# A change to a kernel

A Trainium2 kernel in Tile for eight cores. Each change is traced through the code before it is run; then its result is given, and at the end why.

## The inputs

From the reference program:

~~~python
kernel_name = 'mk_xattn_ffn_d2_seqx_r8_c8e7ea'
~~~

The reference program's inputs, by name, type and shape, before any split over the cores:

~~~text
x: bfloat16 [8, 128, 256]
ctx_2048: bfloat16 [8, 128, 256]
L0_xattn_ssm_kernel: bfloat16 [16, 256]
L0_xattn_D: bfloat16 [16]
L0_ffn_Wr: bfloat16 [256, 8]
L0_ffn_Wg: bfloat16 [8, 256, 256]
L0_ffn_Wu: bfloat16 [8, 256, 256]
L0_ffn_Wd: bfloat16 [8, 256, 256]
L1_xattn_theta_w: bfloat16 [64, 128]
L1_xattn_theta_b: bfloat16 [64]
L1_xattn_phi_w: bfloat16 [64, 128]
L1_xattn_phi_b: bfloat16 [64]
L1_xattn_g_w: bfloat16 [64, 128]
L1_xattn_g_b: bfloat16 [64]
L1_xattn_ln_gamma: bfloat16 [64, 256]
L1_xattn_ln_beta: bfloat16 [64, 256]
L1_xattn_out_w: bfloat16 [128, 64]
L1_xattn_out_b: bfloat16 [128]
L1_ffn_gate_w: bfloat16 [32, 256]
L1_ffn_w11: bfloat16 [32, 128, 256]
L1_ffn_w33: bfloat16 [32, 128, 256]
L1_ffn_w22: bfloat16 [32, 256, 128]
L1_ffn_sw1: bfloat16 [256, 256]
L1_ffn_sw2: bfloat16 [256, 256]
L1_ffn_sw3: bfloat16 [256, 256]
~~~

## The kernel

This version passes the check below.

~~~python
from concourse import mybir
import concourse.bass as bass
from concourse.kernels.custom_comms import mesh
A = mybir.ActivationFunctionType
O = mybir.AluOpType
X = mybir.AxisListType.X
BF = mybir.dt.bfloat16
HF = mybir.dt.float16
F32 = mybir.dt.float32
G = [list(range(8))]
S8 = ("core_a", "core_b", "hbm")
def input_shard_spec():
    r = {n: (S8, None, None) for n in ("x", "ctx_2048", "L1_ffn_w11", "L1_ffn_w33", "L1_ffn_w22")}
    for n in ("L1_ffn_sw1", "L1_ffn_sw3", "L1_ffn_sw2"):
        r[n] = (S8, None)
    return r
def kernel(tc, ins, outs):
    nc = tc.nc
    E = mybir.EngineType
    with tc.tile_pool(name="sb", bufs=1) as sb, tc.tile_pool(name="wk", bufs=2) as wk, tc.tile_pool(
        name="ps", bufs=2, space=bass.MemoryType.PSUM
    ) as ps, tc.tile_pool(name="acc", bufs=1, space=bass.MemoryType.PSUM) as accp, tc.tile_pool(
        name="dr", bufs=1, space=bass.MemoryType.DRAM
    ) as dr:
        wallA = sb.tile([128, 8, 4, 4, 128], BF, name="wallA")
        wallB = sb.tile([128, 8, 4, 256], BF, name="wallB")
        wallS = sb.tile([128, 8, 2, 96], BF, name="wallS")
        every = sb.tile([128, 8, 256], BF, name="every")
        with tc.collective(
            replica_groups=G, shared_outs=[wallA[:], wallB[:], wallS[:], every[:]], sems=6
        ) as co, tc.manual_schedule(engines={E.PE, E.Activation, E.Pool, E.DVE, E.SP}):
            body(tc, ins, outs, sb, wk, ps, accp, dr, wallA, wallB, wallS, every, co)
W1 = 4
W3 = (6, 2, 1, 2, 6, 6)
def body(tc, ins, outs, sb, wk, ps, accp, dr, wallA, wallB, wallS, every, co):
    nc = tc.nc
    V, S, P, T = nc.vector, nc.scalar, nc.gpsimd, nc.tensor
    ld = nc.sync.dma_start
    cnt = [0]
    def mtile(shape, dt, tag="m"):
        cnt[0] += 1
        return ps.tile(shape, dt, name=f"pm{cnt[0]}", tag=tag)
    def sbt(name, shape, dt):
        return sb.tile(shape, dt, name=name)
    ssm = ins["L0_xattn_ssm_kernel"]
    pad = dr.tile([1, 384], BF, name="pad")
    zr = sbt("zr", [1, 128], BF)
    V.memset(zr[:], 0.0)
    nc.scalar.dma_start(pad[:, 128:384], ssm[0:1, :])
    nc.scalar.dma_start(pad[:, 0:128], zr[:])
    ctx = sbt("ctx", [128, 256], BF)
    ld(ctx[:], ins["ctx_2048"][0])
    x0 = sbt("x0", [128, 256], BF)
    ld(x0[:], ins["x"][0])
    TT = sbt("TT", [128, 16, 256], BF)
    s_ap, p_ap = ssm[:, :], pad[:, :]
    for lo, hi in ((1, 4), (4, 8), (8, 12), (12, 16)):
        src = bass.AP(s_ap.tensor, s_ap.offset + lo * 256 - 127, [[1, 128], [256, hi - lo], [1, 256]])
        ld(TT[:, lo:hi, :], src)
    ld(TT[:, 0, :], bass.AP(p_ap.tensor, p_ap.offset + 1, [[1, 128], [1, 256]]))
    raw = {}
    for n in ("w11", "w33", "w22"):
        raw[n] = sbt("raw" + n, [128, 4 * 256], BF)
    for n in ("w11", "w33"):
        ld(raw[n][:].rearrange("p (e d) -> p e d", e=4), ins["L1_ffn_" + n].rearrange("e i d -> i e d"))
    wr = sbt("wr", [128, 2, 8], BF)
    ld(wr[:], ins["L0_ffn_Wr"].rearrange("(c p) e -> p c e", p=128))
    Wg, Wu, Wd = (sbt(n, [128, 8, 2, 256], BF) for n in ("Wg", "Wu", "Wd"))
    shst = sbt("shst", [128, 256], BF)
    thph = sbt("thph", [128, 128], BF)
    small = [(shst[k * 32 : k * 32 + 32, :], ins["L1_ffn_" + n][:, :]) for k, n in enumerate(("sw1", "sw3", "sw2", "gate_w"))]
    small += [(thph[k * 64 : k * 64 + 64, :], ins["L1_xattn_" + n][:, :]) for k, n in enumerate(("theta_w", "phi_w"))]
    for half in range(2):
        for t, n in ((Wg, "L0_ffn_Wg"), (Wu, "L0_ffn_Wu"), (Wd, "L0_ffn_Wd")):
            ld(t[:, half * 4 : half * 4 + 4], ins[n][half * 4 : half * 4 + 4].rearrange("e (c p) i -> p e c i", p=128))
            if half == 0:
                for _ in range(2):
                    ld(*small.pop(0))
    ld(
        raw["w22"][:].rearrange("p (e c i) -> p e c i", e=4, c=2),
        ins["L1_ffn_w22"].rearrange("e (c p) i -> p e c i", p=128),
    )
    ident = sbt("ident", [128, 128], BF)
    P.memset(ident[:], 1.0)
    P.affine_select(ident[:], ident[:], pattern=[[-1, 128]], compare_op=O.is_equal, fill=0.0, base=0, channel_multiplier=1)
    msk = sbt("msk", [128, 128], BF)
    P.memset(msk[:], 1.0)
    P.affine_select(msk[:], msk[:], pattern=[[1, 128]], compare_op=O.is_ge, fill=0.0, base=-127, channel_multiplier=1)
    Dc = sbt("Dc", [128, 1], BF)
    P.dma_start(Dc[:], ins["L0_xattn_D"][:].unsqueeze(1).to_broadcast([16, 8]))
    bd = sbt("bd", [128, 16, 8], BF)
    P.memset(bd[:], 1.0)
    P.affine_select(bd[:], bd[:], pattern=[[-8, 16], [0, 8]], compare_op=O.is_ge, fill=0.0, base=0, channel_multiplier=1)
    P.affine_select(bd[:], bd[:], pattern=[[8, 16], [0, 8]], compare_op=O.is_ge, fill=0.0, base=7, channel_multiplier=-1)
    mhalf = sbt("mhalf", [128, 1], F32)
    V.memset(mhalf[:], -0.5)
    fz = sbt("fz", [128, 512], BF)
    V.memset(fz[:], 0.5)
    onesr = sbt("onesr", [128, 256], BF)
    V.memset(onesr[:], 1.0)
    def warm(t, n):
        for _ in range(n):
            T.matmul(t[:], fz[:, 0:128], fz[:], start=True, stop=True, skip_group_check=True)
    onesF = sbt("onesF", [128, 64], F32)
    V.memset(onesF[:], 1.0 / 128.0)
    dmy = sbt("dmy", [128, 4], F32)
    S.activation(dmy[:, 0:1], mhalf[:], A.Silu)
    identh = sbt("identh", [128, 128], HF)
    V.tensor_copy(identh[:], ident[:])
    ident256 = sbt("ident256", [128, 128], BF)
    V.tensor_scalar(ident256[:], ident[:], 256.0, None, op0=O.mult)
    identF = sbt("identF", [128, 128], F32)
    V.tensor_copy(identF[:], ident[:])
    ident16 = sbt("ident16", [128, 128], BF)
    V.tensor_scalar(ident16[:], ident[:], 16.0, None, op0=O.mult)
    def lnstats(src, k):
        st = sbt(f"st{k}", [128, 6], F32)
        V.bn_stats(st[:], src)
        mv = sbt(f"mv{k}", [128, 2], F32)
        V.bn_aggr(mv[:], st[:])
        rs = sbt(f"rs{k}", [128, 1], F32)
        V.tensor_scalar(mv[:, 1:2], mv[:, 1:2], 1e-5, None, op0=O.add)
        P.tensor_tensor(rs[:], mv[:, 1:2], mhalf[:], op=O.pow)
        return mv, rs
    def center(src, mv, k):
        xc = sbt(f"xc{k}", [128, 256], HF)
        V.tensor_scalar(xc[:], src, mv[:, 0:1], None, op0=O.subtract)
        return xc
    def normT(xc, rs, k):
        dgr = sbt(f"dgr{k}", [128, 128], HF)
        V.tensor_scalar(dgr[:], identh[:], rs[:], None, op0=O.mult)
        d = [sbt(f"xnT{k}{c}", [128, 128], HF) for c in range(2)]
        for c in range(2):
            pt = mtile([128, 128], F32)
            T.matmul(pt[:], xc[:, c * 128 : (c + 1) * 128], dgr[:], start=True, stop=True)
            (V.tensor_copy if c == 0 else S.copy)(d[c][:], pt[:])
        return d
    def transpose2(src, name, copy):
        pt = mtile([128, 2, 128], HF)
        for c in range(2):
            T.transpose(pt[:, c, :], src[:, c * 128 : (c + 1) * 128], identh[:])
        d = sbt(name, [128, 2, 128], HF)
        copy(d[:], pt[:])
        return d
    wt = accp.tile([128, 512], F32, name="wt", tag="acc2")
    warm(wt, 3)
    crev = sbt("crev", [128, 2, 128], BF)
    V.tensor_copy(crev[:, 0, :], ctx[:, 127::-1])
    V.tensor_copy(crev[:, 1, :], ctx[:, 255:127:-1])
    ctp = mtile([128, 2, 128], F32)
    for c in range(2):
        T.matmul(ctp[:, c, :], crev[:, c, :], ident[:], start=True, stop=True)
    ctxT = sbt("ctxT", [128, 2, 128], HF)
    S.mul(ctxT[:], ctp[:], 0.25)
    q = sbt("q", [128, 256], HF)
    kv = [sbt(f"kv{c}", [128, 16, 8, 8], HF) for c in range(2)]
    def mkkv(e, c, hf):
        cc = ctxT[:, c, hf * 64 : hf * 64 + 64].rearrange("p (h i) -> p h i", i=8)
        e.tensor_tensor(
            kv[c][:, hf * 8 : hf * 8 + 8],
            cc.unsqueeze(3).to_broadcast([128, 8, 8, 8]),
            cc.unsqueeze(2).to_broadcast([128, 8, 8, 8]),
            op=O.mult,
        )
    def mask(e, k):
        lo = max(1, k * 4)
        hi = k * 4 + 4
        e.tensor_tensor(
            TT[:, lo:hi, 0:128], TT[:, lo:hi, 0:128], msk[:].unsqueeze(1).to_broadcast([128, hi - lo, 128]), op=O.mult
        )
    mkkv(P, 1, 1)
    st0 = sbt("st0", [128, 6], F32)
    V.bn_stats(st0[:], x0[:])
    mkkv(V, 0, 0)
    mv0 = sbt("mv0", [128, 2], F32)
    V.bn_aggr(mv0[:], st0[:])
    V.tensor_scalar(mv0[:, 1:2], mv0[:, 1:2], 1e-5, 256.0, op0=O.add, op1=O.mult)
    rq = sbt("rq", [128, 1], F32)
    P.tensor_tensor(rq[:], mv0[:, 1:2], mhalf[:], op=O.pow)
    mkkv(V, 1, 0)
    bdD = sbt("bdD", [128, 128], BF)
    V.tensor_scalar(bdD[:], bd[:].rearrange("p a b -> p (a b)"), Dc[:], None, op0=O.mult)
    V.tensor_scalar(q[:], x0[:], mv0[:, 0:1], rq[:], op0=O.subtract, op1=O.mult)
    mkkv(P, 0, 1)
    for k in range(4):
        mask(V, k)
    wq = sbt("wq", [128, 256], HF)
    P.tensor_tensor(wq[:], ctx[:], q[:], op=O.mult)
    warm(wt, 6)
    qT = transpose2(q, "qT", S.copy)
    x1p = accp.tile([128, 256], F32, name="x1p", tag="acc")
    T.matmul(x1p[:], ident[:], x0[:], start=True, stop=False, skip_group_check=True)
    prod = sbt("prod", [128, 2, 8, 16, 8], HF)
    for hf in range(2):
        for lc in range(2):
            yt = mtile([128, 8, 8, 8], F32, tag="g" if lc == 0 else "u")
            for h in (1, 2, 3, 4, 5, 6, 7, 0):
                hh = hf * 8 + h
                o = yt[:, h].rearrange("p i j -> p (i j)")
                r0 = kv[0][:, hh].rearrange("p i j -> p (i j)")
                r1 = kv[1][:, hh].rearrange("p i j -> p (i j)")
                if lc == 0:
                    T.matmul(o, TT[:, hh, 0:128], r0, start=True, stop=True)
                else:
                    T.matmul(o, TT[:, hh, 128:256], r0, start=True, stop=False)
                    T.matmul(o, TT[:, hh, 0:128], r1, start=False, stop=True)
            qv = qT[:, lc, hf * 64 : hf * 64 + 64].rearrange("p (h i) -> p h i", i=8)
            V.tensor_tensor(
                prod[:, lc, :, hf * 8 : hf * 8 + 8, :].rearrange("p i h j -> p h i j"),
                yt[:],
                qv.unsqueeze(3).to_broadcast([128, 8, 8, 8]),
                op=O.mult,
            )
    dps = mtile([128, 256], F32)
    T.matmul(dps[:], bdD[:], wq[:], start=True, stop=True)
    dsb = sbt("dsb", [128, 256], HF)
    S.copy(dsb[:], dps[:])
    dt_ = sbt("dt_", [128, 256], HF)
    P.tensor_tensor(dt_[:], dsb[:], ctx[:], op=O.mult)
    gwn = sbt("gwn", [64, 128], BF)
    P.dma_start(gwn[:], ins["L1_xattn_g_w"][:, :])
    outw = sbt("outw", [128, 64], BF)
    P.dma_start(outw[:], ins["L1_xattn_out_w"][:, :])
    sm = {}
    for n, r in (("theta_b", 64), ("phi_b", 64)):
        sm[n] = sbt(n, [r, 1], BF)
        P.dma_start(sm[n][:], ins["L1_xattn_" + n][:].unsqueeze(1))
    ownA = sbt("ownA", [128, 4, 4, 128], BF)
    ownB = sbt("ownB", [128, 4, 256], BF)
    def owntr(hf):
        pt = mtile([128, 2, 4, 128], BF)
        for k in range(2):
            for w in range(2):
                for dc in range(2):
                    o = (hf * 2 + k) * 256 + dc * 128
                    T.transpose(pt[:, k, w * 2 + dc, :], raw[("w11", "w33")[w]][:, o : o + 128], ident[:])
        S.copy(ownA[:, hf * 2 : hf * 2 + 2], pt[:])
    owntr(0)
    for lc in range(2):
        if lc == 1:
            T.matmul(x1p[:], ident16[:], dt_[:], start=False, stop=False, skip_group_check=True)
        for i in range(8):
            T.matmul(
                x1p[:, lc * 128 : lc * 128 + 128],
                prod[:, lc, i].rearrange("p h j -> p (h j)"),
                ident256[:],
                start=False,
                stop=(i == 7),
                skip_group_check=True,
            )
    x1 = sbt("x1", [128, 256], F32)
    mv1, rs1 = lnstats(x1p[:], 1)
    outbr, gbr = sbt("outbr", [1, 128], BF), sbt("gbr", [1, 64], BF)
    P.dma_start(outbr[:], ins["L1_xattn_out_b"][:].unsqueeze(0))
    P.dma_start(gbr[:], ins["L1_xattn_g_b"][:].unsqueeze(0))
    gamma, beta = sbt("gamma", [64, 256], BF), sbt("beta", [64, 256], BF)
    P.dma_start(gamma[:], ins["L1_xattn_ln_gamma"][:, :])
    P.dma_start(beta[:], ins["L1_xattn_ln_beta"][:, :])
    xc1 = center(x1p[:], mv1, 1)
    S.copy(x1[:], x1p[:])
    owntr(1)
    warm(wt, W1)
    y0 = accp.tile([128, 256], F32, name="y0", tag="acc2")
    T.matmul(y0[:], identF[:], x1[:], start=True, stop=False)
    xn1T = normT(xc1, rs1, 1)
    def bcast(dst, src_, k, pat):
        co.remote_dma_broadcast_einops(dst, src_, remote_sem=co.sems[k], repeat=pat)
        co.wait_inc(co.sems[k], 16, acquire=[dst])
    def bcastA(k):
        bcast(wallA[:, :, 2 * k : 2 * k + 2], ownA[:, 2 * k : 2 * k + 2], k, "R p k a f -> S p R k a f")
    lp = mtile([128, 8], F32)
    for c in range(2):
        T.matmul(lp[:], xn1T[c][:], wr[:, c, :], start=(c == 0), stop=(c == 1))
    def up0(e2):
        gp = mtile([128, 2, 2, 128], F32, tag="g")
        up = mtile([128, 2, 2, 128], F32, tag="u")
        for W, pt in ((Wg, gp), (Wu, up)):
            for e in range(2):
                for c in range(2):
                    for hc in range(2):
                        T.matmul(
                            pt[:, c, e, :],
                            W[:, e2 * 2 + e, hc, c * 128 : c * 128 + 128],
                            xn1T[hc][:],
                            start=(hc == 0),
                            stop=(hc == 1),
                        )
        return gp, up
    lg = lp
    m8 = sbt("m8", [128, 8], F32)
    V.max(m8[:], lg[:])
    nb = sbt("nb", [128, 1], F32)
    V.tensor_scalar(nb[:], m8[:, 0:1], m8[:, 1:2], -0.5, op0=O.add, op1=O.mult)
    th0 = sbt("th0", [128, 8], F32)
    S.activation(th0[:], lg[:], A.Tanh, bias=nb[:])
    sel = sbt("sel", [128, 8], F32)
    V.tensor_scalar(sel[:], lg[:], m8[:, 1:2], 0.5, op0=O.is_ge, op1=O.mult)
    c0 = sbt("c0", [128, 8], HF)
    V.scalar_tensor_tensor(c0[:], th0[:], 1.0, sel[:], op0=O.add, op1=O.mult)
    cb0 = sbt("cb0", [128, 8, 128], BF)
    fl = lambda t: t[:].rearrange("p c e t -> p c (e t)")
    def silu0(gp, up):
        sg = wk.tile([128, 2, 2, 128], BF, name="sg", tag="sg")
        S.activation(sg[:], gp[:], A.Silu)
        us = wk.tile([128, 2, 2, 128], HF, name="us", tag="us")
        S.copy(us[:], up[:])
        return sg, us
    def act0(e2, sg, us):
        cbv = cb0[:, e2 * 2 : e2 * 2 + 2, :].rearrange("p e t -> p (e t)").unsqueeze(1).to_broadcast([128, 2, 256])
        V.tensor_scalar(sg[:], sg[:], 7.0, -7.0, op0=O.min, op1=O.max)
        hu = wk.tile([128, 2, 2, 128], BF, name="hu", tag="hu")
        V.tensor_tensor(hu[:], sg[:], us[:], op=O.mult)
        hc_ = wk.tile([128, 2, 2, 128], BF, name="hc_", tag="hc_")
        V.tensor_tensor(fl(hc_), fl(hu), cbv, op=O.mult)
        return hc_
    def down0(e2, hc_):
        for e in range(2):
            for c in range(2):
                T.matmul(
                    y0[:],
                    hc_[:, c, e, :],
                    Wd[:, e2 * 2 + e, c, :],
                    start=False,
                    stop=(e2 == 3 and e == 1 and c == 1),
                )
    def cbc0(qd):
        cp = mtile([128, 4, 128], F32)
        for e in range(4):
            T.matmul(cp[:, e, :], c0[:, qd * 4 + e : qd * 4 + e + 1].to_broadcast([128, 128]), ident[:], start=True, stop=True)
        S.copy(cb0[:, qd * 4 : qd * 4 + 4, :], cp[:])
    p0 = up0(0)
    sg0 = silu0(*p0)
    p1 = up0(1)
    cbc0(0)
    smp = mtile([128, 576], BF)
    T.transpose(smp[:, 0:128], thph[:], ident[:])
    T.transpose(smp[:, 128:192], gwn[:], ident[:64, :64])
    for dc in range(2):
        T.transpose(smp[:, 192 + dc * 128 : 320 + dc * 128], shst[:, dc * 128 : dc * 128 + 128], ident[:])
    T.transpose(smp[:64, 448:576], outw[:], ident[:])
    h0 = act0(0, *sg0)
    sg1 = silu0(*p1)
    p2 = up0(2)
    cbc0(1)
    ownS = sbt("ownS", [128, 2, 96], BF)
    gaT = sbt("gaT", [128, 2, 32], BF)
    shv = smp[:, 192:448].rearrange("p (a f) -> p a f", a=2)
    S.copy(ownS[:], shv[:, :, 0:96])
    bcast(wallS[:], ownS[:], 3, "R p a f -> S p R a f")
    bcastA(0)
    bcastA(1)
    down0(0, h0)
    h1 = act0(1, *sg1)
    sg2 = silu0(*p2)
    smT = sbt("smT", [128, 192], BF)
    S.copy(smT[:], smp[:, 0:192])
    outwT = sbt("outwT", [64, 128], BF)
    S.copy(outwT[:], smp[:64, 448:576])
    S.copy(gaT[:], shv[:, :, 96:128])
    p3 = up0(3)
    down0(1, h1)
    h2 = act0(2, *sg2)
    sg3 = silu0(*p3)
    S.activation(dmy[:, 1:2], mhalf[:], A.Exp)
    x3p = accp.tile([128, 256], F32, name="x3p", tag="acc")
    T.matmul(x3p[:], ident[:], ctx[:], start=True, stop=False)
    T.matmul(x3p[:], outbr[:], onesr[0:1, :], start=False, stop=False)
    thp = mtile([64, 256], F32)
    T.matmul(thp[:], smT[:, 0:64], ctx[:], start=True, stop=True)
    pt = mtile([128, 4, 256], BF, tag="g")
    for k in range(4):
        for c in range(2):
            o = k * 256 + c * 128
            T.transpose(pt[:, k, c * 128 : c * 128 + 128], raw["w22"][:, o : o + 128], ident[:])
    down0(2, h2)
    h3 = act0(3, *sg3)
    theta = sbt("theta", [64, 256], HF)
    S.activation(theta[:], thp[:], A.Identity, bias=sm["theta_b"][:])
    S.copy(ownB[:], pt[:])
    bcast(wallB[:], ownB[:], 2, "R p a f -> S p R a f")
    down0(3, h3)
    mv2, rs2 = lnstats(y0[:], 2)
    xc2 = center(y0[:], mv2, 2)
    x2 = sbt("x2", [128, 256], F32)
    S.copy(x2[:], y0[:])
    pgT = sbt("pgT", [128, 128], HF)
    V.tensor_scalar(pgT[:], smT[:, 64:192], rs2[:], None, op0=O.mult)
    wt2 = mtile([128, 512], F32)
    warm(wt2, W3[0])
    php = mtile([64, 256], F32)
    T.matmul(php[:], pgT[:, 0:64], xc2[:], start=True, stop=True)
    phi = sbt("phi", [64, 256], HF)
    V.tensor_scalar(phi[:], php[:], sm["phi_b"][:], None, op0=O.add)
    scp = mtile([128, 2, 256], F32, tag="g")
    for c in range(2):
        T.matmul(scp[:, c, :], theta[:, c * 128 : c * 128 + 128], phi[:], start=True, stop=True)
    gxp = mtile([128, 2, 64], F32)
    for c in range(2):
        T.matmul(gxp[:, c, :], xc2[:, c * 128 : c * 128 + 128], pgT[:, 64:128], start=True, stop=False)
        T.matmul(gxp[:, c, :], onesr[0:1, 0:128], gbr[:], start=False, stop=True)
    gx = sbt("gx", [128, 2, 65], HF)
    P.memset(gx[:, :, 64:65], 1.0)
    s13 = sbt("s13", [128, 2, 2, 256], BF)
    for wi in range(2):
        P.tensor_copy(
            s13[:, wi].rearrange("p a (r f) -> p r a f", f=32), wallS[:, :, :, wi * 32 : wi * 32 + 32]
        )
    S.copy(gx[:, :, 0:64], gxp[:])
    stp = mtile([128, 2, 256], F32, tag="u")
    for sc in range(2):
        T.matmul(stp[:, sc, :], phi[:, sc * 128 : sc * 128 + 128], theta[:], start=(sc == 0), stop=False, skip_group_check=True)
    wt3 = accp.tile([128, 512], F32, name="wt3", tag="acc2")
    nmx = sbt("nmx", [128, 2], BF)
    V.tensor_reduce(nmx[:], scp[:], axis=X, op=O.max, negate=True)
    pT = sbt("pT", [128, 2, 256], BF)
    for sc in range(2):
        for c in range(2):
            T.matmul(
                stp[:, sc, c * 128 : c * 128 + 128],
                nmx[:, c : c + 1].to_broadcast([128, 128]),
                ident[:],
                start=False,
                stop=True,
                skip_group_check=True,
            )
    S.activation(pT[:], stp[:], A.Exp)
    T.matmul(x3p[:], identF[:], x2[:], start=False, stop=False)
    warm(wt3, W3[1])
    ttp = mtile([128, 2, 65], F32)
    for c in range(2):
        for sc in range(2):
            T.matmul(ttp[:, c, :], pT[:, sc, c * 128 : c * 128 + 128], gx[:, sc, :], start=(sc == 0), stop=(sc == 1))
    rsm = sbt("rsm", [128, 2], F32)
    V.reciprocal(rsm[:], ttp[:, :, 64])
    tt = sbt("tt", [128, 2, 64], HF)
    S.mul(tt[:, 1, :], ttp[:, 1, 0:64], rsm[:, 1:2])
    V.tensor_scalar(tt[:, 0, :], ttp[:, 0, 0:64], rsm[:, 0:1], None, op0=O.mult)
    S.activation(dmy[:, 2:3], mhalf[:], A.Silu)
    warm(wt3, W3[2])
    tx = mtile([64, 2, 128], HF)
    for c in range(2):
        T.transpose(tx[:, c, :], tt[:, c, :], identh[:])
    tx = tx[:].rearrange("p c t -> p (c t)")
    st = sbt("lst", [128, 6], F32)
    V.bn_stats(st[:], tt[:].rearrange("p c l -> p (c l)"))
    sq = sbt("sq", [128, 2], F32)
    V.bn_aggr(sq[:], st[:])
    V.scalar_tensor_tensor(sq[:, 1:2], sq[:, 0:1], sq[:, 0:1], sq[:, 1:2], op0=O.mult, op1=O.add)
    warm(wt3, W3[3])
    mmp = mtile([64, 2], F32)
    T.matmul(mmp[:], onesF[:], sq[:], start=True, stop=True)
    warm(wt3, W3[4])
    ngm = sbt("ngm", [64, 1], F32)
    V.tensor_scalar(ngm[:], mmp[:, 0:1], -1.0, None, op0=O.mult)
    vv = sbt("vv", [64, 1], F32)
    e2 = sbt("e2", [64, 1], F32)
    V.tensor_scalar(e2[:], mmp[:, 1:2], 1e-5, None, op0=O.add)
    V.scalar_tensor_tensor(vv[:], mmp[:, 0:1], ngm[:], e2[:], op0=O.mult, op1=O.add)
    lrs = sbt("lrs", [64, 1], F32)
    P.tensor_tensor(lrs[:], vv[:], mhalf[:64, :], op=O.pow)
    z = sbt("z", [64, 256], F32)
    V.scalar_tensor_tensor(z[:], tx, ngm[:], gamma[:], op0=O.add, op1=O.mult)
    z2 = sbt("z2", [64, 256], F32)
    V.scalar_tensor_tensor(z2[:], z[:], lrs[:], beta[:], op0=O.mult, op1=O.add)
    hr = sbt("hr", [64, 256], BF)
    V.tensor_scalar(hr[:], z2[:], 0.0, None, op0=O.max)
    T.matmul(x3p[:], outwT[:], hr[:], start=False, stop=True)
    mv3, rs3 = lnstats(x3p[:], 3)
    xc3 = center(x3p[:], mv3, 3)
    x3 = sbt("x3", [128, 256], F32)
    S.copy(x3[:], x3p[:])
    warm(wt3, W3[5])
    xn3T = normT(xc3, rs3, 3)
    gtp = mtile([128, 32], F32)
    for c in range(2):
        T.matmul(gtp[:], xn3T[c][:], gaT[:, c, :], start=(c == 0), stop=(c == 1))
    gp = mtile([128, 4, 128], F32, tag="g")
    up = mtile([128, 4, 128], F32, tag="u")
    for wi, pt in ((0, gp), (1, up)):
        for e in range(2):
            for dc in range(2):
                T.matmul(
                    pt[:, e, :], s13[:, wi, dc, e * 128 : e * 128 + 128], xn3T[dc][:], start=(dc == 0), stop=(dc == 1)
                )
    th1 = sbt("th1", [128, 32], F32)
    S.activation(th1[:], gtp[:], A.Tanh, scale=0.5)
    gm = sbt("gm", [128, 8], F32)
    gv = gtp[:].rearrange("p (g k) -> p g k", k=4)
    V.tensor_reduce(gm[:], gv, axis=X, op=O.max)
    gs = sbt("gs", [128, 8], F32)
    V.max(gs[:], gm[:])
    sig = sbt("sig", [128, 32], F32)
    V.tensor_scalar(sig[:], th1[:], 0.5, 0.5, op0=O.mult, op1=O.add)
    pen = sbt("pen", [128, 8], F32)
    V.tensor_scalar(pen[:], gm[:], gs[:, 3:4], -1e30, op0=O.is_lt, op1=O.mult)
    ml = sbt("ml", [128, 32], F32)
    V.tensor_tensor(
        ml[:].rearrange("p (g k) -> p g k", k=4), gv, pen[:].unsqueeze(2).to_broadcast([128, 8, 4]), op=O.add
    )
    sgs = sbt("sgs", [128, 2, 128], BF)
    S.activation(sgs[:], gp[:, 0:2, :], A.Silu)
    t8 = sbt("t8", [128, 8], F32)
    V.max(t8[:], ml[:])
    ws = sbt("ws", [128, 32], BF)
    wsum = sbt("wsum", [128, 1], F32)
    rk = lambda t: t[:].rearrange("p (r k) -> p r k", k=4)
    V.scalar_tensor_tensor(
        ws[:].rearrange("p (k r) -> p r k", r=8), rk(ml), t8[:, 5:6], rk(sig), op0=O.is_ge, op1=O.mult, accum_out=wsum[:]
    )
    hsh = sbt("hsh", [128, 2, 128], BF)
    V.tensor_tensor(hsh[:], sgs[:], up[:, 0:2, :], op=O.mult)
    y1 = accp.tile([128, 256], F32, name="y1", tag="acc")
    hh = []
    def up1(gi):
        k, r0 = gi // 2, (gi % 2) * 4
        gp = mtile([128, 4, 128], F32, tag="g")
        up = mtile([128, 4, 128], F32, tag="u")
        for wi, pt in ((0, gp), (2, up)):
            for e in range(4):
                for dc in range(2):
                    T.matmul(pt[:, e, :], wallA[:, r0 + e, k, wi + dc, :], xn3T[dc][:], start=(dc == 0), stop=(dc == 1))
        return gp, up
    def silu1(gp):
        sg = wk.tile([128, 4, 128], BF, name="sg4", tag="sg4")
        S.activation(sg[:], gp[:], A.Silu)
        return sg
    def mul1(gi, sg, up):
        hu = sbt(f"hu4_{gi}", [128, 4, 128], BF)
        V.tensor_tensor(hu[:], sg[:], up[:], op=O.mult)
        return hu
    def cmul1(gi, hu):
        hc_ = sbt(f"hc4_{gi}", [128, 4, 128], BF)
        V.tensor_tensor(hc_[:], hu[:], cb[:, gi * 4 : gi * 4 + 4, :], op=O.mult)
        hh.append(hc_)
    def down1(gi):
        k, r0 = gi // 2, (gi % 2) * 4
        for e in range(4):
            T.matmul(y1[:], hh[gi][:, e, :], wallB[:, r0 + e, k, :], start=(gi == 0 and e == 0), stop=(gi == 7 and e == 3))
    pp = up1(0)
    sgc = silu1(pp[0])
    hus = []
    cd = dr.tile([32, 128], BF, name="cd")
    c1T = sbt("c1T", [32, 128], BF)
    cb = sbt("cb", [128, 32, 128], BF)
    for gi in range(8):
        nx = up1(gi + 1) if gi < 7 else None
        if gi == 0:
            ctp1 = mtile([32, 128], BF)
            T.transpose(ctp1[:], ws[:], ident[:])
            S.copy(c1T[:], ctp1[:])
            ld(cd[:, :], c1T[:])
            cda = cd[:, :]
            for h in range(4):
                ld(cb[:, h * 8 : h * 8 + 8, :], bass.AP(cda.tensor, cda.offset + h * 1024, [[0, 128], [128, 8], [1, 128]]))
        hus.append(mul1(gi, sgc, pp[1]))
        if gi == 0:
            rw = sbt("rw", [128, 1], F32)
            V.reciprocal(rw[:], wsum[:])
            V.tensor_scalar(rw[:], rw[:], 2.5, None, op0=O.mult)
        if gi >= 5:
            cmul1(gi - 5, hus[gi - 5])
        if nx:
            sgc = silu1(nx[0])
        pp = nx
    ysp = mtile([128, 256], F32)
    for c in range(2):
        T.matmul(ysp[:], hsh[:, c, :], wallS[:, :, c, 64:96], start=(c == 0), stop=(c == 1))
    for gi in range(8):
        if gi >= 3:
            cmul1(gi, hus[gi])
        down1(gi)
    x3s = sbt("x3s", [128, 256], F32)
    V.tensor_tensor(x3s[:], ysp[:], x3[:], op=O.add)
    x4 = sbt("x4", [128, 256], BF)
    V.scalar_tensor_tensor(x4[:], y1[:], rw[:], x3s[:], op0=O.mult, op1=O.add)
    for h in range(2):
        bcast(every[h * 64 : h * 64 + 64], x4[h * 64 : h * 64 + 64, :], 4 + h, "R p f -> S p R f")
    ov = outs[0].rearrange("b p l -> p b l")
    for h in range(2):
        ld(ov[h * 64 : h * 64 + 64], every[h * 64 : h * 64 + 64])
~~~

## The check

Each version is built for the chip and then run in the instruction-level simulator with its race detector on. The run must end, and the outputs must be finite and agree with the reference within bounds. A version can fail by a data race, a semaphore race, a deadlock, NaN or inf, wrong values, a read of memory that it has not written, or a refusal by the build. The simulator fills memory that was never written with NaN and refuses most reads of bytes that still belong to an earlier tile. Tile gives a tile its slot at its first write; tiles of one tag take their slots in the order in which the code first writes them, while other ready work may be reordered; a deadlock over slots is found when the kernel is built.

## Change 1, to the kernel above

~~~diff
--- before.py
+++ after.py
@@ -27,7 +27,7 @@
         wallS = sb.tile([128, 8, 2, 96], BF, name="wallS")
         every = sb.tile([128, 8, 256], BF, name="every")
         with tc.collective(
-            replica_groups=G, shared_outs=[wallA[:], wallB[:], wallS[:], every[:]], sems=6
+            replica_groups=G, shared_outs=[wallA[:], wallB[:], wallS[:], every[:]], sems=7
         ) as co, tc.manual_schedule(engines={E.PE, E.Activation, E.Pool, E.DVE, E.SP}):
             body(tc, ins, outs, sb, wk, ps, accp, dr, wallA, wallB, wallS, every, co)
 W1 = 4
@@ -43,26 +43,30 @@
     def sbt(name, shape, dt):
         return sb.tile(shape, dt, name=name)
     ssm = ins["L0_xattn_ssm_kernel"]
-    pad = dr.tile([1, 384], BF, name="pad")
-    zr = sbt("zr", [1, 128], BF)
+    pad = dr.tile([9, 384], BF, name="pad")
+    zr = sbt("zr", [9, 128], BF)
     V.memset(zr[:], 0.0)
-    nc.scalar.dma_start(pad[:, 128:384], ssm[0:1, :])
-    nc.scalar.dma_start(pad[:, 0:128], zr[:])
+    nc.scalar.dma_start(pad[1:9, 128:384], ssm[8:16, :])
     ctx = sbt("ctx", [128, 256], BF)
     ld(ctx[:], ins["ctx_2048"][0])
+    nc.scalar.dma_start(pad[0:1, 128:384], ssm[0:1, :])
+    ld(pad[:, 0:128], zr[:])
     x0 = sbt("x0", [128, 256], BF)
     ld(x0[:], ins["x"][0])
     TT = sbt("TT", [128, 16, 256], BF)
     s_ap, p_ap = ssm[:, :], pad[:, :]
-    for lo, hi in ((1, 4), (4, 8), (8, 12), (12, 16)):
+    for lo, hi in ((1, 4), (4, 8)):
         src = bass.AP(s_ap.tensor, s_ap.offset + lo * 256 - 127, [[1, 128], [256, hi - lo], [1, 256]])
         ld(TT[:, lo:hi, :], src)
-    ld(TT[:, 0, :], bass.AP(p_ap.tensor, p_ap.offset + 1, [[1, 128], [1, 256]]))
     raw = {}
     for n in ("w11", "w33", "w22"):
         raw[n] = sbt("raw" + n, [128, 4 * 256], BF)
     for n in ("w11", "w33"):
         ld(raw[n][:].rearrange("p (e d) -> p e d", e=4), ins["L1_ffn_" + n].rearrange("e i d -> i e d"))
+    ld(TT[:, 0, :], bass.AP(p_ap.tensor, p_ap.offset + 1, [[1, 128], [1, 256]]))
+    for lo in (8, 12):
+        src = bass.AP(p_ap.tensor, p_ap.offset + (lo - 7) * 384 + 1, [[1, 128], [384, 4], [1, 256]])
+        ld(TT[:, lo : lo + 4, :], src)
     wr = sbt("wr", [128, 2, 8], BF)
     ld(wr[:], ins["L0_ffn_Wr"].rearrange("(c p) e -> p c e", p=128))
     Wg, Wu, Wd = (sbt(n, [128, 8, 2, 256], BF) for n in ("Wg", "Wu", "Wd"))
@@ -101,7 +105,7 @@
     def warm(t, n):
         for _ in range(n):
             T.matmul(t[:], fz[:, 0:128], fz[:], start=True, stop=True, skip_group_check=True)
-    onesF = sbt("onesF", [128, 64], F32)
+    onesF = sbt("onesF", [128, 128], F32)
     V.memset(onesF[:], 1.0 / 128.0)
     dmy = sbt("dmy", [128, 4], F32)
     S.activation(dmy[:, 0:1], mhalf[:], A.Silu)
@@ -182,14 +186,14 @@
     V.tensor_scalar(bdD[:], bd[:].rearrange("p a b -> p (a b)"), Dc[:], None, op0=O.mult)
     V.tensor_scalar(q[:], x0[:], mv0[:, 0:1], rq[:], op0=O.subtract, op1=O.mult)
     mkkv(P, 0, 1)
-    for k in range(4):
+    for k in range(2):
         mask(V, k)
     wq = sbt("wq", [128, 256], HF)
     P.tensor_tensor(wq[:], ctx[:], q[:], op=O.mult)
     warm(wt, 6)
     qT = transpose2(q, "qT", S.copy)
-    x1p = accp.tile([128, 256], F32, name="x1p", tag="acc")
-    T.matmul(x1p[:], ident[:], x0[:], start=True, stop=False, skip_group_check=True)
+    xr = accp.tile([128, 256], F32, name="xr", tag="acc")
+    T.matmul(xr[:], ident[:], x0[:], start=True, stop=False, skip_group_check=True)
     prod = sbt("prod", [128, 2, 8, 16, 8], HF)
     for hf in range(2):
         for lc in range(2):
@@ -217,14 +221,6 @@
     S.copy(dsb[:], dps[:])
     dt_ = sbt("dt_", [128, 256], HF)
     P.tensor_tensor(dt_[:], dsb[:], ctx[:], op=O.mult)
-    gwn = sbt("gwn", [64, 128], BF)
-    P.dma_start(gwn[:], ins["L1_xattn_g_w"][:, :])
-    outw = sbt("outw", [128, 64], BF)
-    P.dma_start(outw[:], ins["L1_xattn_out_w"][:, :])
-    sm = {}
-    for n, r in (("theta_b", 64), ("phi_b", 64)):
-        sm[n] = sbt(n, [r, 1], BF)
-        P.dma_start(sm[n][:], ins["L1_xattn_" + n][:].unsqueeze(1))
     ownA = sbt("ownA", [128, 4, 4, 128], BF)
     ownB = sbt("ownB", [128, 4, 256], BF)
     def owntr(hf):
@@ -238,30 +234,36 @@
     owntr(0)
     for lc in range(2):
         if lc == 1:
-            T.matmul(x1p[:], ident16[:], dt_[:], start=False, stop=False, skip_group_check=True)
+            T.matmul(xr[:], ident16[:], dt_[:], start=False, stop=False, skip_group_check=True)
         for i in range(8):
             T.matmul(
-                x1p[:, lc * 128 : lc * 128 + 128],
+                xr[:, lc * 128 : lc * 128 + 128],
                 prod[:, lc, i].rearrange("p h j -> p (h j)"),
                 ident256[:],
                 start=False,
                 stop=(i == 7),
                 skip_group_check=True,
             )
-    x1 = sbt("x1", [128, 256], F32)
-    mv1, rs1 = lnstats(x1p[:], 1)
+    mv1, rs1 = lnstats(xr[:], 1)
+    gwn = sbt("gwn", [64, 128], BF)
+    P.dma_start(gwn[:], ins["L1_xattn_g_w"][:, :])
+    outw = sbt("outw", [128, 2, 64], BF)
+    for c in range(2):
+        P.dma_start(outw[:, c, :], ins["L1_xattn_out_w"][:, :])
+    sm = {}
+    for n, r in (("theta_b", 64), ("phi_b", 64)):
+        sm[n] = sbt(n, [r, 1], BF)
+        P.dma_start(sm[n][:], ins["L1_xattn_" + n][:].unsqueeze(1))
     outbr, gbr = sbt("outbr", [1, 128], BF), sbt("gbr", [1, 64], BF)
     P.dma_start(outbr[:], ins["L1_xattn_out_b"][:].unsqueeze(0))
     P.dma_start(gbr[:], ins["L1_xattn_g_b"][:].unsqueeze(0))
-    gamma, beta = sbt("gamma", [64, 256], BF), sbt("beta", [64, 256], BF)
-    P.dma_start(gamma[:], ins["L1_xattn_ln_gamma"][:, :])
-    P.dma_start(beta[:], ins["L1_xattn_ln_beta"][:, :])
-    xc1 = center(x1p[:], mv1, 1)
-    S.copy(x1[:], x1p[:])
+    gamma, beta = sbt("gamma", [128, 128], BF), sbt("beta", [128, 128], BF)
+    for t, n in ((gamma, "L1_xattn_ln_gamma"), (beta, "L1_xattn_ln_beta")):
+        for c in range(2):
+            P.dma_start(t[c * 64 : c * 64 + 64, :], ins[n][:, c * 128 : c * 128 + 128])
+    xc1 = center(xr[:], mv1, 1)
     owntr(1)
     warm(wt, W1)
-    y0 = accp.tile([128, 256], F32, name="y0", tag="acc2")
-    T.matmul(y0[:], identF[:], x1[:], start=True, stop=False)
     xn1T = normT(xc1, rs1, 1)
     def bcast(dst, src_, k, pat):
         co.remote_dma_broadcast_einops(dst, src_, remote_sem=co.sems[k], repeat=pat)
@@ -299,90 +301,86 @@
     V.scalar_tensor_tensor(c0[:], th0[:], 1.0, sel[:], op0=O.add, op1=O.mult)
     cb0 = sbt("cb0", [128, 8, 128], BF)
     fl = lambda t: t[:].rearrange("p c e t -> p c (e t)")
-    def silu0(gp, up):
+    def silu0(gp, up, evac):
         sg = wk.tile([128, 2, 2, 128], BF, name="sg", tag="sg")
         S.activation(sg[:], gp[:], A.Silu)
-        us = wk.tile([128, 2, 2, 128], HF, name="us", tag="us")
-        S.copy(us[:], up[:])
-        return sg, us
+        if evac:
+            us = wk.tile([128, 2, 2, 128], HF, name="us", tag="us")
+            S.copy(us[:], up[:])
+            up = us
+        return sg, up
     def act0(e2, sg, us):
         cbv = cb0[:, e2 * 2 : e2 * 2 + 2, :].rearrange("p e t -> p (e t)").unsqueeze(1).to_broadcast([128, 2, 256])
         V.tensor_scalar(sg[:], sg[:], 7.0, -7.0, op0=O.min, op1=O.max)
         hu = wk.tile([128, 2, 2, 128], BF, name="hu", tag="hu")
-        V.tensor_tensor(hu[:], sg[:], us[:], op=O.mult)
+        V.tensor_tensor(fl(hu), fl(sg), cbv, op=O.mult)
         hc_ = wk.tile([128, 2, 2, 128], BF, name="hc_", tag="hc_")
-        V.tensor_tensor(fl(hc_), fl(hu), cbv, op=O.mult)
+        V.tensor_tensor(hc_[:], hu[:], us[:], op=O.mult)
         return hc_
     def down0(e2, hc_):
         for e in range(2):
             for c in range(2):
                 T.matmul(
-                    y0[:],
+                    xr[:],
                     hc_[:, c, e, :],
                     Wd[:, e2 * 2 + e, c, :],
                     start=False,
                     stop=(e2 == 3 and e == 1 and c == 1),
+                    skip_group_check=True,
                 )
     def cbc0(qd):
         cp = mtile([128, 4, 128], F32)
         for e in range(4):
             T.matmul(cp[:, e, :], c0[:, qd * 4 + e : qd * 4 + e + 1].to_broadcast([128, 128]), ident[:], start=True, stop=True)
         S.copy(cb0[:, qd * 4 : qd * 4 + 4, :], cp[:])
+    bcastA(0)
+    bcastA(1)
     p0 = up0(0)
-    sg0 = silu0(*p0)
+    sg0 = silu0(*p0, True)
     p1 = up0(1)
     cbc0(0)
-    smp = mtile([128, 576], BF)
+    smp = mtile([128, 320], BF)
     T.transpose(smp[:, 0:128], thph[:], ident[:])
     T.transpose(smp[:, 128:192], gwn[:], ident[:64, :64])
-    for dc in range(2):
-        T.transpose(smp[:, 192 + dc * 128 : 320 + dc * 128], shst[:, dc * 128 : dc * 128 + 128], ident[:])
-    T.transpose(smp[:64, 448:576], outw[:], ident[:])
+    T.transpose(smp[:, 192:320], outw[:].rearrange("p c l -> p (c l)"), ident[:])
     h0 = act0(0, *sg0)
-    sg1 = silu0(*p1)
+    sg1 = silu0(*p1, True)
     p2 = up0(2)
     cbc0(1)
-    ownS = sbt("ownS", [128, 2, 96], BF)
-    gaT = sbt("gaT", [128, 2, 32], BF)
-    shv = smp[:, 192:448].rearrange("p (a f) -> p a f", a=2)
-    S.copy(ownS[:], shv[:, :, 0:96])
-    bcast(wallS[:], ownS[:], 3, "R p a f -> S p R a f")
-    bcastA(0)
-    bcastA(1)
     down0(0, h0)
     h1 = act0(1, *sg1)
-    sg2 = silu0(*p2)
-    smT = sbt("smT", [128, 192], BF)
-    S.copy(smT[:], smp[:, 0:192])
-    outwT = sbt("outwT", [64, 128], BF)
-    S.copy(outwT[:], smp[:64, 448:576])
-    S.copy(gaT[:], shv[:, :, 96:128])
+    sg2 = silu0(*p2, False)
+    smT = sbt("smT", [128, 320], BF)
+    S.copy(smT[:], smp[:])
     p3 = up0(3)
     down0(1, h1)
     h2 = act0(2, *sg2)
-    sg3 = silu0(*p3)
+    sg3 = silu0(*p3, False)
     S.activation(dmy[:, 1:2], mhalf[:], A.Exp)
-    x3p = accp.tile([128, 256], F32, name="x3p", tag="acc")
-    T.matmul(x3p[:], ident[:], ctx[:], start=True, stop=False)
-    T.matmul(x3p[:], outbr[:], onesr[0:1, :], start=False, stop=False)
     thp = mtile([64, 256], F32)
     T.matmul(thp[:], smT[:, 0:64], ctx[:], start=True, stop=True)
-    pt = mtile([128, 4, 256], BF, tag="g")
+    theta = sbt("theta", [64, 256], HF)
+    S.activation(theta[:], thp[:], A.Identity, bias=sm["theta_b"][:])
+    down0(2, h2)
+    h3 = act0(3, *sg3)
+    down0(3, h3)
+    mv2, rs2 = lnstats(xr[:], 2)
+    xc2 = center(xr[:], mv2, 2)
+    shp = mtile([128, 2, 128], BF)
+    for dc in range(2):
+        T.transpose(shp[:, dc, :], shst[:, dc * 128 : dc * 128 + 128], ident[:])
+    pt = mtile([128, 4, 256], BF, tag="u")
     for k in range(4):
         for c in range(2):
             o = k * 256 + c * 128
             T.transpose(pt[:, k, c * 128 : c * 128 + 128], raw["w22"][:, o : o + 128], ident[:])
-    down0(2, h2)
-    h3 = act0(3, *sg3)
-    theta = sbt("theta", [64, 256], HF)
-    S.activation(theta[:], thp[:], A.Identity, bias=sm["theta_b"][:])
+    ownS = sbt("ownS", [128, 2, 96], BF)
+    gaT = sbt("gaT", [128, 2, 32], BF)
+    S.copy(ownS[:], shp[:, :, 0:96])
+    S.copy(gaT[:], shp[:, :, 96:128])
+    bcast(wallS[:], ownS[:], 3, "R p a f -> S p R a f")
     S.copy(ownB[:], pt[:])
     bcast(wallB[:], ownB[:], 2, "R p a f -> S p R a f")
-    down0(3, h3)
-    mv2, rs2 = lnstats(y0[:], 2)
-    xc2 = center(y0[:], mv2, 2)
-    x2 = sbt("x2", [128, 256], F32)
-    S.copy(x2[:], y0[:])
     pgT = sbt("pgT", [128, 128], HF)
     V.tensor_scalar(pgT[:], smT[:, 64:192], rs2[:], None, op0=O.mult)
     wt2 = mtile([128, 512], F32)
@@ -400,11 +398,6 @@
         T.matmul(gxp[:, c, :], onesr[0:1, 0:128], gbr[:], start=False, stop=True)
     gx = sbt("gx", [128, 2, 65], HF)
     P.memset(gx[:, :, 64:65], 1.0)
-    s13 = sbt("s13", [128, 2, 2, 256], BF)
-    for wi in range(2):
-        P.tensor_copy(
-            s13[:, wi].rearrange("p a (r f) -> p r a f", f=32), wallS[:, :, :, wi * 32 : wi * 32 + 32]
-        )
     S.copy(gx[:, :, 0:64], gxp[:])
     stp = mtile([128, 2, 256], F32, tag="u")
     for sc in range(2):
@@ -424,51 +417,59 @@
                 skip_group_check=True,
             )
     S.activation(pT[:], stp[:], A.Exp)
-    T.matmul(x3p[:], identF[:], x2[:], start=False, stop=False)
+    T.matmul(xr[:], ident[:], ctx[:], start=False, stop=False, skip_group_check=True)
+    T.matmul(xr[:], outbr[:], onesr[0:1, :], start=False, stop=False, skip_group_check=True)
     warm(wt3, W3[1])
-    ttp = mtile([128, 2, 65], F32)
-    for c in range(2):
+    ttps = []
+    for c in range(2):
+        ttp = mtile([128, 65], F32)
         for sc in range(2):
-            T.matmul(ttp[:, c, :], pT[:, sc, c * 128 : c * 128 + 128], gx[:, sc, :], start=(sc == 0), stop=(sc == 1))
+            T.matmul(ttp[:], pT[:, sc, c * 128 : c * 128 + 128], gx[:, sc, :], start=(sc == 0), stop=(sc == 1))
+        ttps.append(ttp)
     rsm = sbt("rsm", [128, 2], F32)
-    V.reciprocal(rsm[:], ttp[:, :, 64])
+    for c in (1, 0):
+        V.reciprocal(rsm[:, c : c + 1], ttps[c][:, 64:65])
     tt = sbt("tt", [128, 2, 64], HF)
-    S.mul(tt[:, 1, :], ttp[:, 1, 0:64], rsm[:, 1:2])
-    V.tensor_scalar(tt[:, 0, :], ttp[:, 0, 0:64], rsm[:, 0:1], None, op0=O.mult)
+    S.mul(tt[:, 1, :], ttps[1][:, 0:64], rsm[:, 1:2])
+    V.tensor_scalar(tt[:, 0, :], ttps[0][:, 0:64], rsm[:, 0:1], None, op0=O.mult)
     S.activation(dmy[:, 2:3], mhalf[:], A.Silu)
     warm(wt3, W3[2])
-    tx = mtile([64, 2, 128], HF)
-    for c in range(2):
-        T.transpose(tx[:, c, :], tt[:, c, :], identh[:])
-    tx = tx[:].rearrange("p c t -> p (c t)")
+    ttf = tt[:].rearrange("p c l -> p (c l)")
     st = sbt("lst", [128, 6], F32)
-    V.bn_stats(st[:], tt[:].rearrange("p c l -> p (c l)"))
+    V.bn_stats(st[:], ttf)
     sq = sbt("sq", [128, 2], F32)
     V.bn_aggr(sq[:], st[:])
     V.scalar_tensor_tensor(sq[:, 1:2], sq[:, 0:1], sq[:, 0:1], sq[:, 1:2], op0=O.mult, op1=O.add)
     warm(wt3, W3[3])
-    mmp = mtile([64, 2], F32)
+    mmp = mtile([128, 2], F32)
     T.matmul(mmp[:], onesF[:], sq[:], start=True, stop=True)
+    tx = mtile([128, 128], HF)
+    T.transpose(tx[:], ttf, identh[:])
     warm(wt3, W3[4])
-    ngm = sbt("ngm", [64, 1], F32)
+    ngm = sbt("ngm", [128, 1], F32)
     V.tensor_scalar(ngm[:], mmp[:, 0:1], -1.0, None, op0=O.mult)
-    vv = sbt("vv", [64, 1], F32)
-    e2 = sbt("e2", [64, 1], F32)
+    vv = sbt("vv", [128, 1], F32)
+    e2 = sbt("e2", [128, 1], F32)
     V.tensor_scalar(e2[:], mmp[:, 1:2], 1e-5, None, op0=O.add)
     V.scalar_tensor_tensor(vv[:], mmp[:, 0:1], ngm[:], e2[:], op0=O.mult, op1=O.add)
-    lrs = sbt("lrs", [64, 1], F32)
-    P.tensor_tensor(lrs[:], vv[:], mhalf[:64, :], op=O.pow)
-    z = sbt("z", [64, 256], F32)
-    V.scalar_tensor_tensor(z[:], tx, ngm[:], gamma[:], op0=O.add, op1=O.mult)
-    z2 = sbt("z2", [64, 256], F32)
+    lrs = sbt("lrs", [128, 1], F32)
+    P.tensor_tensor(lrs[:], vv[:], mhalf[:], op=O.pow)
+    s13 = sbt("s13", [128, 2, 2, 256], BF)
+    for wi in range(2):
+        P.tensor_copy(
+            s13[:, wi].rearrange("p a (r f) -> p r a f", f=32), wallS[:, :, :, wi * 32 : wi * 32 + 32]
+        )
+    z = sbt("z", [128, 128], F32)
+    V.scalar_tensor_tensor(z[:], tx[:], ngm[:], gamma[:], op0=O.add, op1=O.mult)
+    z2 = sbt("z2", [128, 128], F32)
     V.scalar_tensor_tensor(z2[:], z[:], lrs[:], beta[:], op0=O.mult, op1=O.add)
-    hr = sbt("hr", [64, 256], BF)
+    hr = sbt("hr", [128, 128], BF)
     V.tensor_scalar(hr[:], z2[:], 0.0, None, op0=O.max)
-    T.matmul(x3p[:], outwT[:], hr[:], start=False, stop=True)
-    mv3, rs3 = lnstats(x3p[:], 3)
-    xc3 = center(x3p[:], mv3, 3)
-    x3 = sbt("x3", [128, 256], F32)
-    S.copy(x3[:], x3p[:])
+    for c in range(2):
+        r = slice(c * 64, c * 64 + 64)
+        T.matmul(xr[:, c * 128 : c * 128 + 128], smT[r, 192:320], hr[r, :], start=False, stop=True, skip_group_check=True)
+    mv3, rs3 = lnstats(xr[:], 3)
+    xc3 = center(xr[:], mv3, 3)
     warm(wt3, W3[5])
     xn3T = normT(xc3, rs3, 3)
     gtp = mtile([128, 32], F32)
@@ -490,7 +491,7 @@
     gs = sbt("gs", [128, 8], F32)
     V.max(gs[:], gm[:])
     sig = sbt("sig", [128, 32], F32)
-    V.tensor_scalar(sig[:], th1[:], 0.5, 0.5, op0=O.mult, op1=O.add)
+    V.tensor_scalar(sig[:], th1[:], 0.5, 0.50000006, op0=O.mult, op1=O.add)
     pen = sbt("pen", [128, 8], F32)
     V.tensor_scalar(pen[:], gm[:], gs[:, 3:4], -1e30, op0=O.is_lt, op1=O.mult)
     ml = sbt("ml", [128, 32], F32)
@@ -509,7 +510,7 @@
     )
     hsh = sbt("hsh", [128, 2, 128], BF)
     V.tensor_tensor(hsh[:], sgs[:], up[:, 0:2, :], op=O.mult)
-    y1 = accp.tile([128, 256], F32, name="y1", tag="acc")
+    y1 = accp.tile([128, 256], F32, name="y1", tag="acc2")
     hh = []
     def up1(gi):
         k, r0 = gi // 2, (gi % 2) * 4
@@ -562,19 +563,19 @@
         if nx:
             sgc = silu1(nx[0])
         pp = nx
-    ysp = mtile([128, 256], F32)
-    for c in range(2):
-        T.matmul(ysp[:], hsh[:, c, :], wallS[:, :, c, 64:96], start=(c == 0), stop=(c == 1))
+    for c in range(2):
+        T.matmul(xr[:], hsh[:, c, :], wallS[:, :, c, 64:96], start=False, stop=(c == 1), skip_group_check=True)
+    x3s = sbt("x3s", [128, 256], F32)
+    S.copy(x3s[:], xr[:])
     for gi in range(8):
         if gi >= 3:
             cmul1(gi, hus[gi])
         down1(gi)
-    x3s = sbt("x3s", [128, 256], F32)
-    V.tensor_tensor(x3s[:], ysp[:], x3[:], op=O.add)
     x4 = sbt("x4", [128, 256], BF)
     V.scalar_tensor_tensor(x4[:], y1[:], rw[:], x3s[:], op0=O.mult, op1=O.add)
-    for h in range(2):
-        bcast(every[h * 64 : h * 64 + 64], x4[h * 64 : h * 64 + 64, :], 4 + h, "R p f -> S p R f")
+    cuts = ((0, 32), (32, 80), (80, 128))
+    for h, (a, b) in enumerate(cuts):
+        bcast(every[a:b], x4[a:b, :], 4 + h, "R p f -> S p R f")
     ov = outs[0].rearrange("b p l -> p b l")
-    for h in range(2):
-        ld(ov[h * 64 : h * 64 + 64], every[h * 64 : h * 64 + 64])
+    for a, b in cuts:
+        ld(ov[a:b], every[a:b])
~~~

### Trace

1. The hunks in diff order.
- `sems=7`.
- `pad` and `zr` grow to nine rows. Heads 8–15 and head 0 load from `pad`; the zero write moves to SP.
- `onesF` becomes [128,128].
- `mask` runs for k = 0, 1 only.
- `x1p`, `y0`, `x3p` and `ysp` merge into `xr`, tag "acc".
- The `gwn`, `outw` and `sm` loads move after `lnstats(xr[:], 1)`. `outw` is doubled; `gamma` and `beta` are folded to [128,128].
- `x1`, `x2` and `x3` disappear. `silu0` gains `evac`; `act0` reorders its products.
- The broadcasts of A move earlier, those of S and B later. `smp` shrinks to 320, `shp` is new, and `pt` moves from tag "g" to "u".
- `ttp` becomes two tiles. The layernorm section works on 128 partitions, and the output matmul becomes two K=64 pieces.
- `s13` moves later. `sig` gets 0.50000006. `y1` goes to "acc2". The output is cut in three.

2. Does the padded read give the same Toeplitz values? Element (p, h, x) for `lo`=8 reads `(8-7)*384 + 1 + p + 384*h + x`. In row 1 the column is 1+p+x, at most 1+127+255 = 383, inside the row. Column 128 holds kernel index 0, so the index is p+x-127, as in the old source. Columns below 128 are the zeros. `lo`=12 reads rows 5 to 8, and `pad[1:9, 128:384]` puts ssm rows 8–15 in rows 1–8. Heads 8–15 therefore need no mask, and `mask` at k=0, 1 covers heads 1–3 and 4–7. All nine rows are written by `ld(pad[:, 0:128], zr[:])` and the two Activation DMAs before the reads. These writes and reads are of one Tile-tracked tile, so the loads wait on the writes' completion.

3. Is `xr` correct as a long accumulator? `T.matmul(xr[:], ident[:], x0[:], start=True, ...)` covers columns 0–255 and sets their written-bits. Every later write has `start=False`, so it adds; `stop=True` changes no bit, as the Trainium skill's PSUM page states. Values: x0 plus attention is x1; `down0` adds the routed experts, giving the old y0; then ctx, `outbr` and the output projection give x3; then the shared expert. `center(xr[:], mv1, 1)` reads before `down0`, and `center(xr[:], mv2, 2)` before the ctx matmul. Those PE–DVE pairs are tracked. `S.copy(x3s[:], xr[:])` takes x3 plus the shared expert, equal to the old sum.

4. Do the PSUM slots fit? Tags m, g and u have two banks each, acc and acc2 one each: eight. In acc2 the order is `wt`, `wt3`, `y1`; `y1` is first written after `warm(wt3, W3[5])`. In u: up0–up3, `pt`, `stp`. `up0(2)` and `up0(3)` need the `us` copies of the first two, both emitted earlier on ACT. `pt` needs up2 released by `act0(2)` and `stp` needs up3 released by `act0(3)`; both precede on DVE. In m: cp0, `smp`, cp1, `thp`, `shp`, `wt2`, `php`, `gxp`, `ttp` twice, `mmp`, `tx`. `thp` waits for `S.copy(smT[:], smp[:])`, which is earlier on ACT; `php` waits for the `ownS` and `gaT` copies; `mmp` and `tx` wait for the two `tt` writes. No wait points forward.

5. Are the new operands legal? `V.tensor_tensor(hc_[:], hu[:], us[:])` for e2 = 2, 3 has one PSUM input. `z` reads `tx` in PSUM and `gamma` in SBUF. `cb0` for e2=2 comes from `cbc0(1)`, emitted before it. `smT` at 320 columns is fully written: 128 + 64 + 128, all rows.

6. Does the folded layernorm line up? `ttf` is [token, (c l)], so `tx` has partition c*64+l and column t. `gamma[c*64:c*64+64, :]` takes columns c*128 onward of the parameter, which matches. `onesF` with 128 columns spreads both means over 128 partitions. `smT[r, 192:320]` has rows c*64+l because `outw` was duplicated before its transpose. Each half of the result is the old projection.

7. The broadcasts: semaphore indices 0–3 and 4, 5, 6 fit seven, each with one use. `ownA` is complete after `owntr(1)`, before `bcastA`. `s13` is read after the S wait. Cuts 0–32, 32–80 and 80–128 cover all partitions; 32 and 48 both divide by 16. Every core sends before it waits, so moving S and B later makes no cycle visible here. The inside of `co` is not printed.

8. What runs side by side in the new output projection?
`T.matmul(xr[:, c * 128 : c * 128 + 128], smT[r, 192:320], hr[r, :], start=False, ...)`
For c=0, r is 0–63: row groups 0 and 1, output columns 0–127 of `xr`. For c=1, r is 64–127: row groups 2 and 3, columns 128–255. Both outputs span all 128 partitions of one bank (256 fp32 is 1 KiB of 2 KiB). The two instructions are neighbours on PE, with no full-array matmul between them.

9. Does anything order those two writes? The operands are both ready once `hr` is written, so no semaphore separates them. The TensorE page of the Trainium skill says that matmuls in different row groups run concurrently, starting about 4 ns apart; each streams 128 columns, over 50 ns. They start and complete in order, but they overlap. The PSUM page says different row tiles may not access one bank at the same time and that software must order them; a measured overlap raised the collision error at four or more columns. Disjoint columns do not help, because the conflict is by bank and quadrant. Tile gives two PE instructions queue order only, which does not cover row tiles. The suspicion stands.

10. Did other K<128 matmuls share this? `outbr` (K=1, row 0) follows a K=128 matmul that uses row group 0, so their row groups intersect. `theta` and `phi` sit on partitions 0–63 throughout. Only step 8's pair uses disjoint row groups into one bank.

11. Remaining places: `sig` shifts by 6e-8, which is harmless. The shared-expert matmuls are K=128.

12. The values, slots and waits all trace through. The one fault is the pair of row tiles writing the bank of `xr` in immediate succession, present on every schedule. The forecast is a PSUM bank conflict reported as a race. The doubt is whether the detector models PE against PE; if it does not, the arithmetic is right and the version would pass.

Verdict before the run: it fails with a data race (chance of passing: 46 in 100).

### Result

The version failed with a data race.

~~~text
concourse.bass_interp.WorkerRaceCondition: Worker process crashed during simulation: 3 (exit code 1), 4 (exit code 1), 5 (exit code 1), 8 (exit code 1)
Worker 3 raised bass_rust.PsumBankConflict: PSUM bank conflict (core 2): PE WRITE(xr_232) and the earlier PE WRITE(xr_232) both use PSUM bank 7, partitions 0-31, and nothing orders them: the earlier instruction is PE instruction #489 and engine PE is only synchronized with PE instructions through #475. PSUM collision: two Tensor Engine matmuls from different row tiles (stationary operands at SBUF partitions 0 and 64, tiling mode 64x128) write the same PSUM bank quadrant (partitions 0-127 and 0-127) without ordering. The PE array runs different row tiles of one tiling mode concurrently; on trn2 [cut]
Prior Instruction I-657 :  PE Matmult wait:S[DVE_88]>=65 out=[dt.float32@xr_232_set:[[256, 128], [1, 128]]] in=[dt.bfloat16@hr_655_set:[[128, 64], [1, 128]], dt.bfloat16@smT_490_set+192:[[320, 64], [1, 128]]] start_tensor_calc=False stop_tensor_calc=True tile_size=(64, 128) tile_position=(0, 0) ldweights=False  layer=timed_kernel
Current Instruction I-658 :  PE Matmult out=[dt.float32@xr_232_set+128:[[256, 128], [1, 128]]] in=[dt.bfloat16@hr_655_set+8192:[[128, 64], [1, 128]], dt.bfloat16@smT_490_set+20672:[[320, 64], [1, 128]]] start_tensor_calc=False stop_tensor_calc=True tile_size=(64, 128) tile_position=(64, 0) ldweights=False  update:S[PE_88]+=8 layer=timed_kernel
Prior Instruction Traceback:
File "kernel.py", line 32, in kernel
body(tc, ins, outs, sb, wk, ps, accp, dr, wallA, wallB, wallS, every, co)
File "kernel.py", line 470, in body
T.matmul(xr[:, c * 128 : c * 128 + 128], smT[r, 192:320], hr[r, :], start=False, stop=True, skip_group_check=True)
~~~

## Trying a fix

Steps 8 and 9 found this fault. The message confirms it at instructions 489 and its predecessor: I-657 and I-658 write `xr_232` in bank 7 from row tiles at partitions 0 and 64, mode 64x128. A repair must remove the row tiling; block-placing `hr` with zeros permits one K=128 matmul.

~~~diff
--- before.py
+++ after.py
@@ -103,4 +103,6 @@
     onesr = sbt("onesr", [128, 256], BF)
     V.memset(onesr[:], 1.0)
+    hr = sbt("hr", [128, 256], BF)
+    V.memset(hr[:], 0.0)
     def warm(t, n):
         for _ in range(n):
@@ -464,9 +466,8 @@
     z2 = sbt("z2", [128, 128], F32)
     V.scalar_tensor_tensor(z2[:], z[:], lrs[:], beta[:], op0=O.mult, op1=O.add)
-    hr = sbt("hr", [128, 128], BF)
-    V.tensor_scalar(hr[:], z2[:], 0.0, None, op0=O.max)
     for c in range(2):
         r = slice(c * 64, c * 64 + 64)
-        T.matmul(xr[:, c * 128 : c * 128 + 128], smT[r, 192:320], hr[r, :], start=False, stop=True, skip_group_check=True)
+        V.tensor_scalar(hr[r, c * 128 : c * 128 + 128], z2[r, :], 0.0, None, op0=O.max)
+    T.matmul(xr[:], smT[:, 192:320], hr[:], start=False, stop=True, skip_group_check=True)
     mv3, rs3 = lnstats(xr[:], 3)
     xc3 = center(xr[:], mv3, 3)
~~~

One full-array matmul now writes all 256 columns, so no pair of row tiles remains. Each half of `hr` meets its own copy of the weights, and the other 64 rows contribute zeros. `hr` grows by 256 bytes per partition, and its early memset fills every off-diagonal byte. The main risk is a second fault in the later broadcasts or output cuts, which the failing run may not have reached. Chance of passing: 86 in 100.

The patched version passed the check.

The pass confirms that one K=128 matmul removes the race and that the folded layernorm, the later broadcasts and the output cuts meet the check; the patched version was not run on a chip. This cures the fault. It gives up the two K=64 row tiles and their overlap, and splits the ReLU into two Vector instructions. The cause says "489 and its predecessor"; #489 is the earlier write, so the pair is #489 and its successor. "A repair must remove the row tiling" is too strict: ordering the second write after the first has completed, or giving each row tile a PSUM bank of its own, also meets the rule.

## Why change 1 failed

The deciding rule, from the Trainium skill's PSUM page, is that different row tiles may not access one bank at the same time, and software must order them. Before the change, `T.matmul(x3p[:], outwT[:], hr[:], ...)` wrote the whole projection from one row tile.

The hazard is real on a chip: that page measures error 1004 for such writes at four or more fp32 columns, and here there are 128. This kernel on a chip: not run.

The trace in hindsight. Step 9 decided the case, from the row groups laid out in step 8, and both hold.

Recounted and holding: the last padded column 1+127+255 = 383 in step 2, the 320 columns of `smT` as 128+64+128 in step 5, and the slot order of tags m, u and acc2 in step 4.

The doubt in step 12, whether the detector models PE against PE, is settled: it does. Step 7 left the inside of `co` open; the patched version keeps that broadcast order and passed.

To carry over. When a change places the operands of two matmuls on different partition groups, as the two column halves are here, check whether they become different row tiles of one tiling mode writing the same PSUM bank and quadrants with nothing ordering them; disjoint columns and PE queue order do not make that safe.
